# A fused AdaLN transformer block in raw Bass: layernorm and modulation, 16-head attention as a paced four-slot software pipeline, and a gated eight-expert FFN on five hand-synchronised engines

A Trainium2 kernel in raw Bass, reviewed for correctness before it was run.

## The reference

~~~python
import numpy as np
import jax
import jax.numpy as jnp
def _softmax(x, axis=-1):
    return jax.nn.softmax(x, axis=axis)
def _gelu(x):
    return jax.nn.gelu(x, approximate=True)
def _silu(x):
    return jax.nn.silu(x)
def _sigmoid(x):
    return jax.nn.sigmoid(x)
def _layernorm(x, axis=-1, eps=1e-05):
    m = jnp.mean(x, axis=axis, keepdims=True)
    v = jnp.var(x, axis=axis, keepdims=True)
    return (x - m) / jnp.sqrt(v + eps)
def _scatter_add(tgt, idx, src, axis=0):
    return tgt.at[idx].add(src)
def _segment_sum(src, seg, n):
    return jax.ops.segment_sum(src, seg, n)
kernel_name = 'mk_adaln_d1_jaxref_r8_92ca05'
def setup_inputs(seed: int=0):
    np.random.seed(seed)
    _w = jnp.asarray
    def _L0_attn_setup():
        import jax, jax.numpy as jnp
        import numpy as np
        D_MODEL = 128
        NUM_HEADS = 16
        HEAD_DIM = D_MODEL // NUM_HEADS
        key = jax.random.key(seed)
        ks = jax.random.split(key, 5)
        B, S = (1, 512)
        scale = 0.02
        return {'x': jax.random.normal(ks[0], (B, S, D_MODEL), dtype=jnp.float32), 'w_q': jax.random.normal(ks[1], (D_MODEL, D_MODEL), dtype=jnp.float32) * scale, 'w_k': jax.random.normal(ks[2], (D_MODEL, D_MODEL), dtype=jnp.float32) * scale, 'w_v': jax.random.normal(ks[3], (D_MODEL, D_MODEL), dtype=jnp.float32) * scale, 'w_o': jax.random.normal(ks[4], (D_MODEL, D_MODEL), dtype=jnp.float32) * scale}
    _L0_attn_in = _L0_attn_setup()
    def _L0_ffn_setup():
        import jax, jax.numpy as jnp
        import numpy as np
        SL, BS, HS, FF, E, TOPK = (256, 2, 128, 512, 8, 2)
        key = jax.random.key(seed)
        ks = jax.random.split(key, 6)
        T = SL * BS
        x = jax.random.normal(ks[0], (SL, BS, HS), jnp.float32)
        scores = jax.random.uniform(ks[1], (T, E), jnp.float32)
        expert_weights = jax.random.uniform(ks[2], (T, TOPK), jnp.float32)
        expert_indices = jax.random.randint(ks[3], (T, TOPK), 0, E, jnp.int32)
        w1 = jax.random.normal(ks[4], (E, HS, FF), jnp.float32) * (1.0 / np.sqrt(HS))
        w2 = jax.random.normal(ks[5], (E, FF, HS), jnp.float32) * (1.0 / np.sqrt(FF))
        bias = jnp.zeros((HS,), jnp.float32)
        return dict(x=x, scores=scores, expert_weights=expert_weights, expert_indices=expert_indices, w1=w1, w2=w2, bias=bias)
    _L0_ffn_in = _L0_ffn_setup()
    _L0_c = _w((lambda *s: np.random.randn(*s).astype(np.float32) * 0.05)(2, 128))
    _L0_wmod = _w((lambda *s: np.random.randn(*s).astype(np.float32) * 0.05)(128, 6 * 128) * 128 ** (-0.5))
    _d = {'L0_attn_x': _L0_attn_in['x'], 'L0_attn_w_q': _L0_attn_in['w_q'], 'L0_attn_w_k': _L0_attn_in['w_k'], 'L0_attn_w_v': _L0_attn_in['w_v'], 'L0_attn_w_o': _L0_attn_in['w_o'], 'L0_ffn_scores': _L0_ffn_in['scores'], 'L0_ffn_expert_weights': _L0_ffn_in['expert_weights'], 'L0_ffn_expert_indices': _L0_ffn_in['expert_indices'], 'L0_ffn_w1': _L0_ffn_in['w1'], 'L0_ffn_w2': _L0_ffn_in['w2'], 'L0_ffn_bias': _L0_ffn_in['bias'], 'L0_c': _L0_c, 'L0_wmod': _L0_wmod}
    _x0 = _d['L0_attn_x']
    _d['L0_attn_x'] = jax.random.normal(jax.random.fold_in(jax.random.key(seed), 1), (2, 1024, 128), dtype=_x0.dtype)
    del _x0
    return _d
def reference(L0_attn_x, L0_attn_w_q, L0_attn_w_k, L0_attn_w_v, L0_attn_w_o, L0_ffn_scores, L0_ffn_expert_weights, L0_ffn_expert_indices, L0_ffn_w1, L0_ffn_w2, L0_ffn_bias, L0_c, L0_wmod):
    def _L0_attn_ref(x, w_q, w_k, w_v, w_o):
        import jax, jax.numpy as jnp
        import numpy as np
        D_MODEL = 128
        NUM_HEADS = 16
        HEAD_DIM = D_MODEL // NUM_HEADS
        B, S, _ = x.shape
        q = x @ w_q.T
        k = x @ w_k.T
        v = x @ w_v.T
        q = q.reshape(B, S, NUM_HEADS, HEAD_DIM)
        k = k.reshape(B, S, NUM_HEADS, HEAD_DIM)
        v = v.reshape(B, S, NUM_HEADS, HEAD_DIM)
        scale = HEAD_DIM ** (-0.5)
        scores = jnp.einsum('bqhd,bkhd->bhqk', q, k) * scale
        weights = jax.nn.softmax(scores, axis=-1)
        out = jnp.einsum('bhqk,bkhd->bqhd', weights, v)
        concat = out.reshape(B, S, D_MODEL)
        return concat @ w_o.T
    def _L0_ffn_ref(x, scores, expert_weights, expert_indices, w1, w2, bias):
        import jax, jax.numpy as jnp
        import numpy as np
        SL, BS, HS, FF, E, TOPK = (256, 2, 128, 512, 8, 2)
        sl, bs, hs = x.shape
        n_exp = w1.shape[0]
        top_k = expert_indices.shape[-1]
        xf = x.reshape(-1, hs)
        flat_idx = expert_indices.reshape(-1)
        flat_w = expert_weights.reshape(-1)
        order = jnp.argsort(flat_idx)
        tok = order // top_k
        tokens_per_expert = jnp.bincount(flat_idx, length=n_exp).astype(jnp.int32)
        xs = xf[tok]
        h = jax.nn.gelu(jax.lax.ragged_dot(xs, w1, tokens_per_expert), approximate=False)
        ys = jax.lax.ragged_dot(h, w2, tokens_per_expert)
        ys = ys * flat_w[order][:, None]
        out = jnp.zeros_like(xf).at[tok].add(ys)
        return out.reshape(sl, bs, hs) + bias
    x = L0_attn_x
    mod = (_silu(L0_c) @ L0_wmod).reshape(L0_c.shape[0], 6, 1, -1)
    sa, ca, ga, sb, cb, gb = (mod[:, 0], mod[:, 1], mod[:, 2], mod[:, 3], mod[:, 4], mod[:, 5])
    ga = (2 * (ga >= 0) - 1) * jnp.maximum(jnp.abs(ga), 0.25)
    gb = (2 * (gb >= 0) - 1) * jnp.maximum(jnp.abs(gb), 0.25)
    h = _layernorm(x, axis=-1) * (1 + ca) + sa
    x = x + ga * _L0_attn_ref(h, L0_attn_w_q, L0_attn_w_k, L0_attn_w_v, L0_attn_w_o)
    h = _layernorm(x, axis=-1) * (1 + cb) + sb
    x = x + gb * _L0_ffn_ref(h, L0_ffn_scores, L0_ffn_expert_weights, L0_ffn_expert_indices, L0_ffn_w1, L0_ffn_w2, L0_ffn_bias)
    return x
_drawn_inputs = setup_inputs
def setup_inputs(seed=0):
    import zlib
    import numpy as np
    out = dict(_drawn_inputs(seed))
    spreads = {'L0_ffn_bias': (0.0, 0.317)}
    factors = {'L0_attn_w_q': 8.0, 'L0_attn_w_k': 8.0, 'L0_attn_w_v': 8.0, 'L0_attn_w_o': 8.0}
    for name, (base, spread) in spreads.items():
        noise = np.random.default_rng([zlib.crc32(name.encode()), seed]).standard_normal(out[name].shape)
        drawn = base * np.exp(spread * noise) if base else spread * noise
        out[name] = jnp.asarray(drawn.astype(out[name].dtype))
    for name, factor in factors.items():
        out[name] = (out[name] * factor).astype(out[name].dtype)
    return out
~~~

## The kernel

A first version; none has passed the check yet.

The kernel computes the whole block on one core. It splits q and k into three bf16 parts spilled to DRAM as six product terms, so scores run as bf16 matmuls at near-fp32 accuracy. Each unit is four heads by 512 queries. Row scores for the next unit give the maxima while column scores of the current unit are exponentiated; the maximum enters as two extra contraction rows. Values accumulate in four PSUM quadrants with a ones column for the softmax sum. The FFN evaluates all experts on the first 512 tokens with a dense gate, and later tokens only receive the gated bias.

~~~python
from contextlib import ExitStack
import concourse.bass as bass
from concourse import mybir
F32 = mybir.dt.float32
BF16 = mybir.dt.bfloat16
I32 = mybir.dt.int32
ALU = mybir.AluOpType
ACT = mybir.ActivationFunctionType
AX = mybir.AxisListType
P = 128
EPS = 1e-5
def adaln_block(nc, x, w_q, w_k, w_v, w_o, expert_weights, expert_indices, w1, w2, bias, c, wmod, out):
    B, S, D = x.shape
    H, HD = 16, 8
    assert D == P and H * HD == D
    T = B * S
    NT = T // P
    TB = S // P
    CH = 512
    NCH = T // CH
    CT = CH // P
    E, _, FF = w1.shape
    FT, TOPK = expert_indices.shape
    assert FT == CH
    FB = FF // P
    PARTS = 3
    TERMS = 6
    ROWS = TERMS * HD
    MROWS = 2
    HG = 64
    QH = 4
    G = B * H // QH
    HALVES = S // CH
    U = G * HALVES
    SLOTS = 4
    KT = S // P
    VC = HD + 1
    SCALE = float(HD) ** -0.5
    XB = KT * QH
    MT = QH * CT
    PRING = 4
    ctx = ExitStack()
    with ctx:
        def sb(name, shape, dt=F32):
            return ctx.enter_context(nc.sbuf_tensor(name, shape, dt))
        def sem(name):
            return ctx.enter_context(nc.semaphore(name))
        q_rows = nc.dram_tensor("q_rows", [B * H, ROWS, S], BF16).ap()
        k_rows = nc.dram_tensor("k_rows", [B * H, ROWS, S], BF16).ap()
        gate_rows = nc.dram_tensor("gate_rows", [E, FT], F32).ap()
        x_sb = sb("x_sb", [P, NT, D])
        xn = sb("xn", [P, NT, D])
        h_t = sb("h_t", [P, T])
        w_nat = sb("w_nat", [P, 4, D])
        w_t = sb("w_t", [P, 3, D])
        wo_g = sb("wo_g", [P, B, D])
        wo_t = sb("wo_t", [P, B, D])
        wmod_sb = sb("wmod_sb", [P, 6 * D])
        c_sb = sb("c_sb", [B, D])
        c_t = sb("c_t", [P, 5, B])
        mod = sb("mod", [P, 6, B])
        sgn = sb("sgn", [P, 2, B])
        mag = sb("mag", [P, 2, B])
        bias_sb = sb("bias_sb", [P, 1])
        gbb = sb("gbb", [P, B])
        gbb_w = sb("gbb_w", [P, B, P])
        gbb_tok = sb("gbb_tok", [P, B, D])
        ident = sb("ident", [P, P])
        ident_b = sb("ident_b", [P, P], BF16)
        ones = sb("ones", [P, P])
        bn = sb("bn", [P, NT, 6])
        mv = sb("mv", [P, NT, 2])
        ve = sb("ve", [P, NT])
        sd = sb("sd", [P, NT])
        rs = sb("rs", [P, 4, NT])
        split = sb("split", [P, NCH, 2, PARTS, CH], BF16)
        resid = sb("resid", [P, 2, CH])
        v_all = sb("v_all", [P, G, KT, QH, VC])
        v_st = sb("v_st", [P, 2, KT, QH, VC])
        q_buf = [sb(f"q_buf{n}", [P, 2, CH], BF16) for n in range(SLOTS)]
        k_buf = [sb(f"k_buf{n}", [P, 2, S], BF16) for n in range(2)]
        negmax = sb("negmax", [P, 2, CT, 2])
        zeros = sb("zeros", [P, CT, 2])
        mparts = sb("mparts", [P, 2, CT, 2, MROWS], BF16)
        mrow_sb = [sb(f"mrow_sb{n}", [2 * MROWS, CH], BF16) for n in range(2)]
        probs = sb("probs", [P, PRING, QH, CH])
        o_sb = sb("o_sb", [P, CH])
        o_rec = sb("o_rec", [P, CT, QH])
        heads = sb("heads", [P, B, HALVES, CT, D])
        heads_t = sb("heads_t", [P, NCH, CH])
        idx_i = sb("idx_i", [P, CT, TOPK], I32)
        idx_f = sb("idx_f", [P, CT, TOPK])
        ew = sb("ew", [P, CT, TOPK])
        hit = sb("hit", [P, E, CT, TOPK])
        gate = sb("gate", [P, CT, E])
        gate_t = sb("gate_t", [E, FT])
        gate_b = sb("gate_b", [P, E, FT])
        h2_t = sb("h2_t", [P, FT])
        w1_sb = [sb(f"w1_sb{n}", [P, FF]) for n in range(2)]
        w2_sb = [sb(f"w2_sb{n}", [P, FB, D]) for n in range(2)]
        act = sb("act", [P, 2, FT])
        acg = sb("acg", [P, 2, FT])
        y_t = sb("y_t", [P, FT])
        res = sb("res", [P, NT, D])
        ps = ctx.enter_context(nc.psum_tensor("ps", [P, 8, 512], F32))
        row_scores = [ps[:, 0:2, :], ps[:, 2:4, :]]
        col_scores = [ps[:, 4, :], ps[:, 5, :]]
        acc = ps[:, 6, :]
        misc = ps[:, 7, :]
        names = ["c_in", "wts_in", "wmod_in", "small_in", "ident_made", "fills_made",
                 "w_turned", "w_turned_sb", "silu", "mod_mm", "mod_made", "gates_made", "wo_made", "wo_turned",
                 "wo_turned_sb", "stats", "var_ready", "sd_ready", "rstd", "xn_made", "xn_turned", "h_made",
                 "qk_mm", "v_mm", "part_high", "resid_made", "part_mid", "part_low", "v_made", "q_spilled",
                 "k_spilled", "v_staged", "gate_made", "gate_turned", "gate_t_sb", "gate_spilled", "gate_b_in",
                 "gbb_made", "gbb_mm", "gbb_tok_made", "x_biased",
                 "row_mm", "max_done", "max_split", "m_turned", "m_copied", "m_rows_a", "m_rows_b",
                 "col_mm", "exp_done", "value_mm", "acc_copied", "o_turned", "o_rec_made", "o_made",
                 "hd_turned", "hd_sb", "proj_mm", "x1_made", "st2", "var2", "sd2", "rstd2", "xn2", "xn2_turned", "h2_made",
                 "w1_in0", "w1_in1", "w2_in0", "w2_in1", "ff1_mm", "gelu_done", "gated", "ff2_mm", "y_sb", "y_turned",
                 "y_added", "stored"]
        s = {n: sem(n) for n in names}
        x_in = [sem(f"x_in{n}") for n in range(NCH)]
        q_in = [sem(f"q_in{n}") for n in range(SLOTS)]
        v_in = [sem(f"v_in{n}") for n in range(2)]
        k_in = [sem(f"k_in{n}") for n in range(2)]
        block = ctx.enter_context(nc.Block())
        x_rows = x.rearrange("b (t p) d -> p (b t) d", p=P)
        out_rows = out.rearrange("b (t p) d -> p (b t) d", p=P)
        q_write = q_rows.rearrange("(b h) (d t) n -> b (h d) t n", b=B, t=TERMS)
        k_write = k_rows.rearrange("(b h) (d t) n -> b (h d) t n", b=B, t=TERMS)
        def load_q(eng, buf, g, half):
            for par in range(2):
                src = q_rows.rearrange("(g r two) w n -> g two w r n", r=2, two=2)[g, par][:, :, half * CH:(half + 1) * CH]
                eng.dma_start(q_buf[buf][HG * par:HG * par + ROWS, :, :], src).then_inc(q_in[buf], 16)
        def load_k(eng, buf, g):
            for par in range(2):
                src = k_rows.rearrange("(g r two) w n -> g two w r n", r=2, two=2)[g, par]
                eng.dma_start(k_buf[buf][HG * par:HG * par + ROWS, :, :], src).then_inc(k_in[buf], 16)
        def stage_values(eng, buf, g):
            eng.dma_start(v_st[:, buf, :, :, :], v_all[:, g, :, :, :]).then_inc(v_in[buf], 16)
        def send_max_rows(eng, v_next, buf, pair):
            eng.wait_ge(s["m_copied"], 2 * v_next - 1 + pair)
            for par in range(2):
                eng.dma_start(q_buf[buf][HG * par + ROWS:HG * par + ROWS + MROWS, pair, :],
                              mrow_sb[pair][MROWS * par:MROWS * par + MROWS, :]).then_inc(
                                  s["m_rows_b" if pair else "m_rows_a"], 16)
        @block.sync
        def _(sp):
            for n in range(NCH):
                sp.dma_start(x_sb[:, n * CT:(n + 1) * CT, :], x_rows[:, n * CT:(n + 1) * CT, :]).then_inc(x_in[n], 16)
                if n == 0:
                    sp.dma_start(wmod_sb[:, :], wmod).then_inc(s["wmod_in"], 16)
            ew_v = expert_weights.rearrange("(t p) k -> p t k", p=P)
            ei_v = expert_indices.rearrange("(t p) k -> p t k", p=P)
            sp.dma_start(ew[:, :, :], ew_v).then_inc(s["small_in"], 16)
            sp.dma_start(idx_i[:, :, :], ei_v).then_inc(s["small_in"], 16)
            for n in range(NCH):
                b, at = n // HALVES, (n % HALVES) * CH
                sp.wait_ge(s["part_high"], 2 * n + 2)
                sp.wait_ge(s["part_mid"], 2 * n + 2)
                sp.wait_ge(s["part_low"], 2 * n + 2)
                t = 0
                for k in (3, 2, 1):
                    sp.dma_start(q_write[b][:, t:t + k, at:at + CH], split[:, n, 0, 0:k, :]).then_inc(s["q_spilled"], 16)
                    t += k
                t = 0
                for part, k in enumerate((3, 2, 1)):
                    sp.dma_start(k_write[b][:, t:t + k, at:at + CH],
                                 split[:, n, 1, part:part + 1, :].to_broadcast([P, k, CH])).then_inc(s["k_spilled"], 16)
                    t += k
            sp.wait_ge(s["q_spilled"], 48 * NCH)
            sp.wait_ge(s["k_spilled"], 48 * NCH)
            sp.wait_ge(s["fills_made"], 6)
            load_k(sp, 0, 0)
            load_q(sp, 0, 0, 0)
            load_q(sp, 1, 0, 1)
            load_k(sp, 1, 1)
            load_q(sp, 2, 1, 0)
            load_q(sp, 3, 1, 1)
            sp.wait_ge(s["v_made"], NT)
            stage_values(sp, 0, 0)
            stage_values(sp, 1, 1)
            sp.wait_ge(s["gate_t_sb"], 1)
            sp.dma_start(gate_rows[:, :], gate_t[:, :]).then_inc(s["gate_spilled"], 16)
            sp.wait_ge(s["gate_spilled"], 16)
            sp.dma_start(gate_b[:, :, :], gate_rows.rearrange("(o e) t -> o e t", o=1).to_broadcast([P, E, FT])).then_inc(s["gate_b_in"], 16)
            send_max_rows(sp, 1, 0, 0)
            send_max_rows(sp, 1, 0, 1)
            def slots(i, last):
                for t in range(SLOTS):
                    u = i * SLOTS + t
                    if not (last and t == SLOTS - 1):
                        send_max_rows(sp, u + 2, (t + 1) % SLOTS, 0)
                        send_max_rows(sp, u + 2, (t + 1) % SLOTS, 1)
                    if not last:
                        sp.wait_ge(s["col_mm"], (u + 1) * XB)
                        load_q(sp, t, i * 2 + t // 2 + 2, t % 2)
                        if t % 2 == 1:
                            load_k(sp, t // 2, i * 2 + t // 2 + 2)
                            sp.wait_ge(s["value_mm"], PRING + KT * (u + 1))
                            stage_values(sp, t // 2, i * 2 + t // 2 + 2)
            with sp.Fori(0, U // SLOTS - 1) as i:
                slots(i, False)
            slots(U // SLOTS - 1, True)
            w1_v = w1.rearrange("e k f -> k e f")
            w2_v = w2.rearrange("e (b p) d -> p e b d", p=P)
            for n in range(2):
                sp.dma_start(w1_sb[n][:, :], w1_v[:, n, :]).then_inc(s[f"w1_in{n}"], 16)
                sp.dma_start(w2_sb[n][:, :, :], w2_v[:, n, :, :]).then_inc(s[f"w2_in{n}"], 16)
            for n in range(1, NCH):
                sp.wait_ge(s["x1_made"], (n + 1) * CT)
                sp.dma_start(out_rows[:, n * CT:(n + 1) * CT, :], res[:, n * CT:(n + 1) * CT, :]).then_inc(s["stored"], 16)
            with sp.Fori(0, E // 2 - 1) as i:
                for n in range(2):
                    sp.wait_ge(s["ff1_mm"], (i * 2 + n + 1) * FB)
                    sp.dma_start(w1_sb[n][:, :], w1_v[:, i * 2 + n + 2, :]).then_inc(s[f"w1_in{n}"], 16)
                    sp.wait_ge(s["ff2_mm"], (i * 2 + n + 1) * FB)
                    sp.dma_start(w2_sb[n][:, :, :], w2_v[:, i * 2 + n + 2, :, :]).then_inc(s[f"w2_in{n}"], 16)
            sp.wait_ge(s["y_added"], CT)
            sp.dma_start(out_rows[:, 0:CT, :], res[:, 0:CT, :]).then_inc(s["stored"], 16)
            sp.wait_ge(s["stored"], 16 * NCH)
        @block.gpsimd
        def _(pool):
            pool.memset(ident[:, :], 0.0).then_inc(s["fills_made"], 1)
            pool.wait_ge(s["fills_made"], 1)
            pool.affine_select(out=ident[:, :], in_=ident[:, :], compare_op=ALU.not_equal, fill=1.0, base=0,
                               pattern=[[-1, P]], channel_multiplier=1).then_inc(s["ident_made"], 1)
            pool.wait_ge(s["ident_made"], 1)
            pool.tensor_copy(ident_b[:, :], ident[:, :]).then_inc(s["ident_made"], 1)
            pool.memset(ones[:, :], 1.0).then_inc(s["fills_made"], 1)
            pool.memset(v_all[:, :, :, :, :], 1.0).then_inc(s["fills_made"], 1)
            pool.memset(k_buf[0][:, :, :], 1.0).then_inc(s["fills_made"], 1)
            pool.memset(k_buf[1][:, :, :], 1.0).then_inc(s["fills_made"], 1)
            pool.memset(zeros[:, :, :], 0.0).then_inc(s["fills_made"], 1)
            for n in range(2 * NCH):
                pool.wait_ge(s["part_mid"], n + 1)
                pool.tensor_tensor(split[:, n // 2, n % 2, 2, :], resid[:, n % 2, :], split[:, n // 2, n % 2, 1, :],
                                   ALU.subtract).then_inc(s["part_low"], 1)
            pool.wait_ge(s["gbb_tok_made"], 1)
            pool.wait_ge(s["xn_made"], NT)
            for n in range(CT, NT):
                pool.tensor_tensor(x_sb[:, n, :], x_sb[:, n, :], gbb_tok[:, n // TB, :], ALU.add).then_inc(s["x_biased"], 1)
            def split_max(v_next):
                for pair in range(2):
                    pool.wait_ge(s["max_done"], 2 + MT * (v_next - 1) + (pair + 1) * MT // 2)
                    pool.tensor_tensor(mparts[:, pair, :, :, 0], negmax[:, pair, :, :], zeros[:, :, :],
                                       ALU.add).then_inc(s["max_split"], 1)
                    pool.wait_ge(s["max_split"], 4 * v_next - 3 + 2 * pair)
                    pool.tensor_tensor(mparts[:, pair, :, :, 1], negmax[:, pair, :, :], mparts[:, pair, :, :, 0],
                                       ALU.subtract).then_inc(s["max_split"], 1)
            pool.wait_ge(s["fills_made"], 6)
            split_max(1)
            def slots(i, last):
                for t in range(SLOTS):
                    u = i * SLOTS + t
                    if not (last and t == SLOTS - 1):
                        split_max(u + 2)
            with pool.Fori(0, U // SLOTS - 1) as i:
                slots(i, False)
            slots(U // SLOTS - 1, True)
        @block.scalar
        def _(ac):
            ac.dma_start(c_sb[:, :], c).then_inc(s["c_in"], 16)
            for n, w in enumerate((w_q, w_k, w_v, w_o)):
                ac.dma_start(w_nat[:, n, :], w).then_inc(s["wts_in"], 16)
            ac.dma_start(bias_sb[:, :], bias.rearrange("(p o) -> p o", o=1)).then_inc(s["small_in"], 16)
            ac.wait_ge(s["w_turned"], 1)
            ac.activation(c_t[:, 0, :], ps[:, 0, 384:384 + B], ACT.Exp, scale=-1.0).then_inc(s["silu"], 1)
            ac.activation(w_t[:, :, :], ps[:, 0, 0:384].rearrange("p (n d) -> p n d", n=3), ACT.Copy).then_inc(s["w_turned_sb"], 1)
            for b in range(B):
                ac.wait_ge(s["var_ready"], b + 1)
                ac.activation(sd[:, b * TB:(b + 1) * TB], ve[:, b * TB:(b + 1) * TB], ACT.Sqrt).then_inc(s["sd_ready"], 1)
            ac.wait_ge(s["mod_made"], 2)
            for n in range(NCH):
                b = n // HALVES
                ac.wait_ge(s["xn_turned"], n + 1)
                ac.activation(h_t[:, n * CH:(n + 1) * CH], ps[:, 2 + n % 2, :], ACT.Identity,
                              bias=mod[:, 0, b:b + 1], scale=mod[:, 1, b:b + 1]).then_inc(s["h_made"], 1)
                for w in range(2):
                    ac.wait_ge(s["qk_mm"], 2 * n + w + 1)
                    ac.activation(split[:, n, w, 0, :], ps[:, 4 + w, :], ACT.Copy).then_inc(s["part_high"], 1)
                ac.wait_ge(s["fills_made"], 3)
                ac.wait_ge(s["v_mm"], n + 1)
                for t in range(CT):
                    tile = n * CT + t
                    ac.activation(v_all[:, (tile // TB) * (G // B):(tile // TB + 1) * (G // B), tile % TB, :, 0:HD],
                                  ps[:, 6, t * P:(t + 1) * P].rearrange("p (q j d) -> p q j d", q=G // B, j=QH),
                                  ACT.Copy).then_inc(s["v_made"], 1)
                for w in range(2):
                    ac.wait_ge(s["resid_made"], 2 * n + w + 1)
                    ac.activation(split[:, n, w, 1, :], resid[:, w, :], ACT.Copy).then_inc(s["part_mid"], 1)
            ac.wait_ge(s["gbb_made"], B + 1)
            ac.wait_ge(s["gbb_mm"], B)
            ac.activation(gbb_tok[:, :, :], ps[:, 1, 0:B * D].rearrange("p (b d) -> p b d", b=B), ACT.Copy).then_inc(s["gbb_tok_made"], 1)
            ac.wait_ge(s["wo_turned"], 1)
            ac.activation(wo_t[:, :, :], ps[:, 7, 0:B * D].rearrange("p (b d) -> p b d", b=B), ACT.Copy).then_inc(s["exp_done"], 2)
            def copy_max(pair, v_next):
                ac.wait_ge(s["m_turned"], 2 * v_next - 1 + pair)
                ac.activation(mrow_sb[pair][:, :], misc_b[0:2 * MROWS, :], ACT.Copy).then_inc(s["m_copied"], 1)
            def copy_acc(u_next):
                ac.wait_ge(s["value_mm"], PRING + KT * u_next)
                ac.activation(o_sb[:, :], acc, ACT.Copy).then_inc(s["acc_copied"], 1)
            misc_b = misc.bitcast(BF16)[:, 0:CH]
            copy_max(0, 1)
            copy_max(1, 1)
            def slots(i, last):
                for t in range(SLOTS):
                    u = i * SLOTS + t
                    for n in range(XB):
                        kt, j = n // QH, n % QH
                        if j == 0:
                            ac.wait_ge(s["value_mm"], KT * u + kt + 1)
                        ac.wait_ge(s["col_mm"], XB * u + n + 1)
                        ac.activation(probs[:, kt % PRING, j, :], col_scores[n % 2], ACT.Exp,
                                      scale=SCALE).then_inc(s["exp_done"], 1)
                        if n == ACC_AFTER and t > 0:
                            copy_acc(u)
                        if not (last and t == SLOTS - 1):
                            if n == MA_AFTER + 1:
                                copy_max(0, u + 2)
                            if n == MB_AFTER + 1:
                                copy_max(1, u + 2)
                copy_acc((i + 1) * SLOTS)
            with ac.Fori(0, U // SLOTS - 1) as i:
                slots(i, False)
            slots(U // SLOTS - 1, True)
            for n in range(NCH):
                ac.wait_ge(s["hd_turned"], n + 1)
                ac.activation(heads_t[:, n, :], ps[:, 4 + n % 2, :], ACT.Copy).then_inc(s["hd_sb"], 1)
            ac.wait_ge(s["var2"], 1)
            ac.activation(sd[:, 0:CT], ve[:, 0:CT], ACT.Sqrt).then_inc(s["sd2"], 1)
            ac.wait_ge(s["xn2_turned"], 1)
            ac.activation(h2_t[:, :], ps[:, 6, :], ACT.Identity, bias=mod[:, 3, 0:1], scale=mod[:, 4, 0:1]).then_inc(s["h2_made"], 1)
            def gelus(i):
                for n in range(2 * FB):
                    g = i * 2 * FB + n
                    ac.wait_ge(s["ff1_mm"], g + 1)
                    ac.wait_ge(s["gated"], g + 1)
                    ac.activation(act[:, n % 2, :], ps[:, n % 2, :], ACT.Gelu).then_inc(s["gelu_done"], 1)
            with ac.Fori(0, E // 2) as i:
                gelus(i)
            ac.wait_ge(s["ff2_mm"], E * FB)
            ac.activation(y_t[:, :], ps[:, 2, :], ACT.Identity, bias=gbb[:, 0:1], scale=mod[:, 5, 0:1]).then_inc(s["y_sb"], 1)
        @block.vector
        def _(ve_):
            v = ve_
            def rstd_chain(a, b, ready_sem, ready, count, chain_sem):
                v.wait_ge(ready_sem, ready)
                v.reciprocal(rs[:, 0, a:b], sd[:, a:b]).then_inc(chain_sem, 1)
                v.wait_ge(chain_sem, count + 1)
                v.tensor_tensor(rs[:, 1, a:b], rs[:, 0, a:b], rs[:, 0, a:b], ALU.mult).then_inc(chain_sem, 1)
                v.wait_ge(chain_sem, count + 2)
                v.tensor_tensor(rs[:, 2, a:b], rs[:, 1, a:b], ve[:, a:b], ALU.mult).then_inc(chain_sem, 1)
                v.wait_ge(chain_sem, count + 3)
                v.tensor_scalar(rs[:, 1, a:b], rs[:, 2, a:b], -0.5, 1.5, ALU.mult, ALU.add).then_inc(chain_sem, 1)
                v.wait_ge(chain_sem, count + 4)
                v.tensor_tensor(rs[:, 3, a:b], rs[:, 0, a:b], rs[:, 1, a:b], ALU.mult).then_inc(chain_sem, 1)
                v.wait_ge(chain_sem, count + 5)
            v.wait_ge(s["silu"], 1)
            v.tensor_scalar(c_t[:, 1, :], c_t[:, 0, :], 1.0, None, ALU.add).then_inc(s["silu"], 1)
            v.wait_ge(s["silu"], 2)
            v.reciprocal(c_t[:, 2, :], c_t[:, 1, :]).then_inc(s["silu"], 1)
            v.wait_ge(s["silu"], 3)
            v.wait_ge(s["w_turned_sb"], 1)
            v.tensor_tensor(c_t[:, 3, :], ps[:, 0, 384:384 + B], c_t[:, 2, :], ALU.mult).then_inc(s["silu"], 1)
            v.wait_ge(s["mod_mm"], 1)
            v.tensor_copy(mod[:, :, :], ps[:, 1, 0:6 * B].rearrange("p (n b) -> p n b", n=6)).then_inc(s["mod_made"], 1)
            v.wait_ge(s["mod_made"], 1)
            v.tensor_scalar(mod[:, 1:5:3, :], mod[:, 1:5:3, :], 1.0, None, ALU.add).then_inc(s["mod_made"], 1)
            done = 0
            for b in range(B):
                for t in range(TB):
                    n = b * TB + t
                    if t % CT == 0:
                        v.wait_ge(x_in[n // CT], 16)
                    v.bn_stats(bn[:, n, :], x_sb[:, n, :]).then_inc(s["stats"], 1)
                    done += 1
                for t in range(TB):
                    n = b * TB + t
                    v.wait_ge(s["stats"], done - TB + t + 1)
                    v.bn_aggr(mv[:, n, :], bn[:, n, :]).then_inc(s["stats"], 1)
                done += TB
                v.wait_ge(s["stats"], done)
                v.tensor_scalar(ve[:, b * TB:(b + 1) * TB], mv[:, b * TB:(b + 1) * TB, 1], EPS, None, ALU.add).then_inc(s["var_ready"], 1)
                rstd_chain(b * TB, (b + 1) * TB, s["sd_ready"], b + 1, 5 * b, s["rstd"])
                for t in range(TB):
                    n = b * TB + t
                    v.tensor_scalar(xn[:, n, :], x_sb[:, n, :], mv[:, n, 0:1], rs[:, 3, n:n + 1],
                                    ALU.subtract, ALU.mult).then_inc(s["xn_made"], 1)
            v.tensor_scalar(sgn[:, :, :], mod[:, 2:6:3, :], 0.0, 2.0, ALU.is_ge, ALU.mult).then_inc(s["gates_made"], 1)
            v.scalar_tensor_tensor(out=mag[:, :, :], in0=mod[:, 2:6:3, :], scalar=-1.0, in1=mod[:, 2:6:3, :],
                                   op0=ALU.mult, op1=ALU.max).then_inc(s["gates_made"], 1)
            v.wait_ge(s["gates_made"], 2)
            v.tensor_scalar(mag[:, :, :], mag[:, :, :], 0.25, None, ALU.max).then_inc(s["gates_made"], 1)
            v.wait_ge(s["gates_made"], 3)
            v.scalar_tensor_tensor(out=mod[:, 2:6:3, :], in0=sgn[:, :, :], scalar=-1.0, in1=mag[:, :, :],
                                   op0=ALU.add, op1=ALU.mult).then_inc(s["gates_made"], 1)
            v.wait_ge(s["gates_made"], 4)
            v.wait_ge(s["wts_in"], 64)
            for b in range(B):
                v.tensor_scalar(wo_g[:, b, :], w_nat[:, 3, :], mod[:, 2, b:b + 1], None, ALU.mult).then_inc(s["wo_made"], 1)
            v.wait_ge(s["small_in"], 48)
            v.tensor_scalar(gbb[:, :], mod[:, 5, :], bias_sb[:, 0:1], None, ALU.mult).then_inc(s["gbb_made"], 1)
            v.wait_ge(s["gbb_made"], 1)
            v.wait_ge(s["fills_made"], 2)
            for b in range(B):
                v.tensor_scalar(gbb_w[:, b, :], ones[:, :], gbb[:, b:b + 1], None, ALU.mult).then_inc(s["gbb_made"], 1)
            for n in range(2 * NCH):
                v.wait_ge(s["part_high"], n + 1)
                if n >= 2:
                    v.wait_ge(s["part_low"], n - 1)
                v.tensor_tensor(resid[:, n % 2, :], ps[:, 4 + n % 2, :], split[:, n // 2, n % 2, 0, :],
                                ALU.subtract).then_inc(s["resid_made"], 1)
            v.tensor_copy(idx_f[:, :, :], idx_i[:, :, :]).then_inc(s["gate_made"], 1)
            v.wait_ge(s["gate_made"], 1)
            for e in range(E):
                v.scalar_tensor_tensor(out=hit[:, e, :, :], in0=idx_f[:, :, :], scalar=float(e), in1=ew[:, :, :],
                                       op0=ALU.is_equal, op1=ALU.mult).then_inc(s["gate_made"], 1)
            v.wait_ge(s["gate_made"], 1 + E)
            v.tensor_reduce(gate[:, :, :].rearrange("p t e -> p e t"), hit[:, :, :, :], AX.X, ALU.add).then_inc(s["gate_made"], 1)
            v.wait_ge(s["gate_turned"], 1)
            v.tensor_copy(gate_t[:, :], ps[0:E, 0, :]).then_inc(s["gate_t_sb"], 1)
            v.wait_ge(s["v_made"], NT)
            v.memset(acc, 0.0).then_inc(s["value_mm"], PRING)
            v.wait_ge(s["gate_t_sb"], 1)
            v.tensor_copy(o_rec[:, 0, 0:1], ones[:, 0:1]).then_inc(s["max_done"], 2)
            def row_max(v_next, m):
                v.wait_ge(s["row_mm"], MT * (v_next - 1) + m + 1)
                j, t = m // CT, m % CT
                v.tensor_reduce(negmax[:, j // 2, t, j % 2:j % 2 + 1], row_scores[m % 2].rearrange("p a k -> p (a k)"),
                                AX.X, ALU.max, negate=True).then_inc(s["max_done"], 1)
            def normalise(u_next, b, quad, half):
                o = misc.rearrange("p (t j w) -> p t j w", t=CT, j=QH)
                v.wait_ge(s["o_turned"], u_next)
                v.reciprocal(o_rec[:, :, :], o[:, :, :, HD]).then_inc(s["o_rec_made"], 1)
                v.wait_ge(s["o_rec_made"], u_next)
                v.tensor_tensor(heads[:, b, half, :, bass.ds(quad * QH * HD, QH * HD)].rearrange("p t (j d) -> p t j d", j=QH), o[:, :, :, 0:HD],
                                o_rec[:, :, :].rearrange("p t (j o) -> p t j o", o=1).to_broadcast([P, CT, QH, HD]),
                                ALU.mult).then_inc(s["o_made"], 1)
            for m in range(MT):
                row_max(1, m)
            def slots(i, last):
                for t in range(SLOTS):
                    u = i * SLOTS + t
                    for m in range(MT):
                        if not (last and t == SLOTS - 1):
                            row_max(u + 2, m)
                        if m == NORM_AFTER and t > 0:
                            normalise(u, i // 2, i % 2 * 2 + (t - 1) // 2, (t - 1) % 2)
                normalise((i + 1) * SLOTS, i // 2, i % 2 * 2 + 1, 1)
            with v.Fori(0, U // SLOTS - 1) as i:
                slots(i, False)
            slots(U // SLOTS - 1, True)
            for n in range(NCH):
                v.wait_ge(s["proj_mm"], n + 1)
                if n == 1:
                    v.wait_ge(s["x_biased"], NT - CT)
                for t in range(CT):
                    v.tensor_tensor(res[:, n * CT + t, :], ps[:, n % 2, t * P:(t + 1) * P], x_sb[:, n * CT + t, :],
                                    ALU.add).then_inc(s["x1_made"], 1)
                if n == 0:
                    for t in range(CT):
                        v.wait_ge(s["x1_made"], t + 1)
                        v.bn_stats(bn[:, t, :], res[:, t, :]).then_inc(s["st2"], 1)
                    for t in range(CT):
                        v.wait_ge(s["st2"], t + 1)
                        v.bn_aggr(mv[:, t, :], bn[:, t, :]).then_inc(s["st2"], 1)
                    v.wait_ge(s["st2"], 2 * CT)
                    v.tensor_scalar(ve[:, 0:CT], mv[:, 0:CT, 1], EPS, None, ALU.add).then_inc(s["var2"], 1)
                    rstd_chain(0, CT, s["sd2"], 1, 0, s["rstd2"])
                    for t in range(CT):
                        v.tensor_scalar(xn[:, t, :], res[:, t, :], mv[:, t, 0:1], rs[:, 3, t:t + 1],
                                        ALU.subtract, ALU.mult).then_inc(s["xn2"], 1)
            v.wait_ge(s["gate_b_in"], 16)
            v.tensor_copy(o_rec[:, 0, 0:1], ones[:, 0:1]).then_inc(s["gated"], 2)
            def gates(i):
                for n in range(2 * FB):
                    g = i * 2 * FB + n
                    v.wait_ge(s["gelu_done"], g + 1)
                    v.tensor_tensor(acg[:, n % 2, :], act[:, n % 2, :], gate_b[:, i * 2 + n // FB, :], ALU.mult).then_inc(s["gated"], 1)
            with v.Fori(0, E // 2) as i:
                gates(i)
            v.wait_ge(s["y_turned"], 1)
            for t in range(CT):
                v.tensor_tensor(res[:, t, :], ps[:, 3, t * P:(t + 1) * P], res[:, t, :], ALU.add).then_inc(s["y_added"], 1)
        @block.tensor
        def _(pe):
            pe.wait_ge(s["ident_made"], 2)
            pe.wait_ge(s["wts_in"], 64)
            pe.wait_ge(s["c_in"], 16)
            for n in range(3):
                pe.transpose(ps[:, 0, n * P:(n + 1) * P], w_nat[:, n, :], ident[:, :])
            pe.transpose(ps[:, 0, 384:384 + B], c_sb[:, :], ident[0:B, 0:B]).then_inc(s["w_turned"], 1)
            pe.wait_ge(s["silu"], 4)
            pe.wait_ge(s["wmod_in"], 16)
            for n in range(6):
                mm = pe.matmul(ps[:, 1, n * B:(n + 1) * B], wmod_sb[:, n * D:(n + 1) * D], c_t[:, 3, :], start=True, stop=True)
            mm.then_inc(s["mod_mm"], 1)
            pe.wait_ge(s["w_turned_sb"], 1)
            def turn_xn(n):
                for t in range(CT):
                    pe.wait_ge(s["xn_made"], n * CT + t + 1)
                    mm = pe.transpose(ps[:, 2 + n % 2, t * P:(t + 1) * P], xn[:, n * CT + t, :], ident[:, :])
                mm.then_inc(s["xn_turned"], 1)
            turn_xn(0)
            for n in range(NCH):
                if n + 1 < NCH:
                    if n >= 1:
                        pe.wait_ge(s["h_made"], n)
                    turn_xn(n + 1)
                pe.wait_ge(s["h_made"], n + 1)
                for w in range(2):
                    if n >= 1:
                        pe.wait_ge(s["resid_made"], 2 * n - 1 + w)
                    pe.matmul(ps[:, 4 + w, :], w_t[:, w, :], h_t[:, n * CH:(n + 1) * CH], start=True, stop=True).then_inc(s["qk_mm"], 1)
                if n >= 1:
                    pe.wait_ge(s["v_made"], n * CT)
                for t in range(CT):
                    mm = pe.matmul(ps[:, 6, t * P:(t + 1) * P], h_t[:, (n * CT + t) * P:(n * CT + t + 1) * P], w_t[:, 2, :],
                                   start=True, stop=True)
                mm.then_inc(s["v_mm"], 1)
            pe.wait_ge(s["gbb_made"], 1 + B)
            for b in range(B):
                pe.matmul(ps[:, 1, b * D:(b + 1) * D], gbb_w[:, b, :], ident[:, :], start=True, stop=True).then_inc(s["gbb_mm"], 1)
            pe.wait_ge(s["wo_made"], B)
            for b in range(B):
                mm = pe.transpose(ps[:, 7, b * D:(b + 1) * D], wo_g[:, b, :], ident[:, :])
            mm.then_inc(s["wo_turned"], 1)
            pe.wait_ge(s["gate_made"], 2 + E)
            for t in range(CT):
                mm = pe.transpose(ps[0:E, 0, t * P:(t + 1) * P], gate[:, t, :], ident[:, :])
            mm.then_inc(s["gate_turned"], 1)
            pe.wait_ge(s["exp_done"], 2)
            pe.wait_ge(s["h_made"], NCH)
            pe.wait_ge(s["value_mm"], PRING)
            misc_b = misc.bitcast(BF16)[:, 0:CH]
            def row_tile(v_next, buf, kbuf, m, first):
                j, t = m // CT, m % CT
                r = HG * (j % 2)
                if m == 0:
                    pe.wait_ge(*q_ready(v_next, buf))
                    if first is not None:
                        pe.wait_ge(k_in[kbuf], first)
                pe.wait_ge(s["max_done"], MT * (v_next - 1) + m + 1)
                for a in range(S // 512):
                    mm = pe.matmul(row_scores[m % 2][:, a, :], q_buf[buf][r:r + ROWS, j // 2, t * P:(t + 1) * P],
                                   k_buf[kbuf][r:r + ROWS, j // 2, a * 512:(a + 1) * 512], start=True, stop=True)
                mm.then_inc(s["row_mm"], 1)
            def turn_max(v_next, pair):
                pe.wait_ge(s["max_split"], 4 * v_next - 2 + 2 * pair)
                for t in range(CT):
                    mm = pe.transpose(misc_b[0:2 * MROWS, t * P:(t + 1) * P],
                                      mparts[:, pair, t, :, :].rearrange("p j w -> p (j w)"), ident_b[:, :])
                mm.then_inc(s["m_turned"], 1)
            def turn_out(u_next):
                pe.wait_ge(s["acc_copied"], u_next)
                for t in range(CT):
                    mm = pe.transpose(misc[:, t * P:(t + 1) * P], o_sb[:, t * P:(t + 1) * P], ident[:, :])
                mm.then_inc(s["o_turned"], 1)
            def q_ready(v_next, buf):
                return q_in[buf], q_count[0]
            q_count = [32]
            k_first = 32
            for m in range(MT):
                row_tile(1, 0, 0, m, k_first if m == 0 else None)
            turn_max(1, 0)
            pe.wait_ge(s["m_copied"], 1)
            turn_max(1, 1)
            def slots(i, last):
                for t in range(SLOTS):
                    u = i * SLOTS + t
                    more = not (last and t == SLOTS - 1)
                    nb = (t + 1) % SLOTS
                    q_count[0] = 32 * (i + 1) if t < SLOTS - 1 else 32 * (i + 2)
                    new_k = None
                    if nb % 2 == 0:
                        new_k = 32 * (i + 1) if t < SLOTS - 1 else 32 * (i + 2)
                    m = 0
                    for n in range(XB):
                        kt, j = n // QH, n % QH
                        r = HG * (j % 2)
                        if n == 0:
                            pe.wait_ge(s["m_rows_a"], 32 * (u + 1))
                        if n == 2:
                            pe.wait_ge(s["m_rows_b"], 32 * (u + 1))
                        pe.wait_ge(s["exp_done"], XB * u + n + 1)
                        pe.matmul(col_scores[n % 2], k_buf[t // 2][r:r + ROWS + MROWS, j // 2, kt * P:(kt + 1) * P],
                                  q_buf[t][r:r + ROWS + MROWS, j // 2, :], start=True, stop=True).then_inc(s["col_mm"], 1)
                        while more and m < MT and m * ROW_PACE <= n * 10:
                            row_tile(u + 2, nb, nb // 2, m, new_k)
                            m += 1
                        if n % QH == 1 and kt >= 1:
                            value_tile_at(u, t, i, kt - 1)
                        if n == TURN_OUT_AFTER and t > 0:
                            pe.wait_ge(s["m_copied"], 2 * (u + 1))
                            turn_out(u)
                        if more and n == MA_AFTER:
                            if t > 0:
                                pe.wait_ge(s["o_made"], u)
                            turn_max(u + 2, 0)
                        if more and n == MB_AFTER:
                            pe.wait_ge(s["m_copied"], 2 * (u + 1) + 1)
                            turn_max(u + 2, 1)
                    value_tile_at(u, t, i, KT - 1)
                    if t == SLOTS - 1:
                        if more:
                            pe.wait_ge(s["m_copied"], 2 * (u + 2))
                        else:
                            pe.wait_ge(s["o_made"], u)
                        turn_out(u + 1)
                        pe.wait_ge(s["o_made"], u + 1)
            def value_tile_at(u, t, i, kt):
                pe.wait_ge(s["exp_done"], 2 + XB * u + QH * (kt + 1))
                if kt == 0:
                    if t % 2 == 0:
                        pe.wait_ge(v_in[t // 2], 16 * (i + 1))
                    if t > 0:
                        pe.wait_ge(s["acc_copied"], u)
                for j in range(QH):
                    mm = pe.matmul(acc[32 * j:32 * j + VC, :], v_st[:, t // 2, kt, j, :], probs[:, kt % PRING, j, :],
                                   start=(kt == 0), stop=(kt == KT - 1))
                mm.then_inc(s["value_mm"], 1)
            with pe.Fori(0, U // SLOTS - 1) as i:
                slots(i, False)
            slots(U // SLOTS - 1, True)
            def turn_heads(n):
                b, half = n // HALVES, n % HALVES
                if n >= 2:
                    pe.wait_ge(s["hd_sb"], n - 1)
                for t in range(CT):
                    mm = pe.transpose(ps[:, 4 + n % 2, t * P:(t + 1) * P], heads[:, b, half, t, :],
                                      ident[:, :])
                mm.then_inc(s["hd_turned"], 1)
            turn_heads(0)
            for n in range(NCH):
                if n + 1 < NCH:
                    turn_heads(n + 1)
                pe.wait_ge(s["hd_sb"], n + 1)
                if n >= 2:
                    pe.wait_ge(s["x1_made"], (n - 1) * CT)
                for t in range(CT):
                    mm = pe.matmul(ps[:, n % 2, t * P:(t + 1) * P], heads_t[:, n, t * P:(t + 1) * P], wo_t[:, n // HALVES, :],
                                   start=True, stop=True)
                mm.then_inc(s["proj_mm"], 1)
            for t in range(CT):
                pe.wait_ge(s["xn2"], t + 1)
                mm = pe.transpose(ps[:, 6, t * P:(t + 1) * P], xn[:, t, :], ident[:, :])
            mm.then_inc(s["xn2_turned"], 1)
            pe.wait_ge(s["h2_made"], 1)
            pe.wait_ge(s["x1_made"], NT)
            def ff1(i, n, count):
                if n % FB == 0:
                    pe.wait_ge(s[f"w1_in{n // FB}"], 16 * (i + 1))
                pe.matmul(ps[:, n % 2, :], w1_sb[n // FB][:, (n % FB) * P:(n % FB + 1) * P], h2_t[:, :],
                          start=True, stop=True).then_inc(s["ff1_mm"], 1)
            def ff2(i, n, start, stop):
                if n % FB == 0:
                    pe.wait_ge(s[f"w2_in{n // FB}"], 16 * (i + 1))
                pe.wait_ge(s["gated"], i * 2 * FB + n + 3)
                pe.matmul(ps[:, 2, :], w2_sb[n // FB][:, n % FB, :], acg[:, n % 2, :], start=start, stop=stop,
                          skip_group_check=True).then_inc(s["ff2_mm"], 1)
            def experts(i, first, last):
                for n in range(2 * FB):
                    if not (last and n == 2 * FB - 1):
                        if n + 1 < 2 * FB:
                            ff1(i, n + 1, None)
                        else:
                            ff1(i + 1, 0, None)
                    ff2(i, n, first and n == 0, last and n == 2 * FB - 1)
            ff1(0, 0, None)
            experts(0, True, False)
            with pe.Fori(1, E // 2 - 1) as i:
                experts(i, False, False)
            experts(E // 2 - 1, False, True)
            pe.wait_ge(s["y_sb"], 1)
            for t in range(CT):
                mm = pe.transpose(ps[:, 3, t * P:(t + 1) * P], y_t[:, t * P:(t + 1) * P], ident[:, :])
            mm.then_inc(s["y_turned"], 1)
ACC_AFTER = 3
TURN_OUT_AFTER = 8
NORM_AFTER = 6
MA_AFTER = 18
MB_AFTER = 29
ROW_PACE = 16
_INS = ["L0_attn_x", "L0_attn_w_q", "L0_attn_w_k", "L0_attn_w_v", "L0_attn_w_o", "L0_ffn_expert_weights",
        "L0_ffn_expert_indices", "L0_ffn_w1", "L0_ffn_w2", "L0_ffn_bias", "L0_c", "L0_wmod"]
def kernel(**inputs):
    import numpy as _np
    import concourse.bacc as _bacc
    from concourse import mybir as _mybir
    from concourse.bass_utils import run_bass_kernel_spmd as _run
    nc = _bacc.Bacc("TRN2", target_bir_lowering=False, num_devices=1)
    arrays, args = {}, []
    for name in _INS:
        a = _np.ascontiguousarray(inputs[name])
        arrays[f"in_{name}_dram"] = a
        args.append(nc.dram_tensor(f"in_{name}_dram", a.shape, _mybir.dt.from_np(a.dtype), kind="ExternalInput").ap())
    out = nc.dram_tensor("out_dram", inputs["L0_attn_x"].shape, _mybir.dt.float32, kind="ExternalOutput").ap()
    adaln_block(nc, *args, out)
    r = _run(nc, [arrays], core_ids=[0])
    return r.results[0]["out_dram"]
~~~

## The check

The check is the build for the chip, then a run in the instruction-level simulator with its race detector on. The run must end, and the outputs must be finite and agree with the reference within bounds. The ways it can end:

A. it passes
B. a data race: two accesses to the same memory (SBUF, PSUM or DRAM) that nothing orders, a PSUM bank conflict among them
C. a semaphore race: a wait that different increments can meet, or an increment or clear that is not ordered with a wait and can change what the wait sees
D. deadlock or hang: instructions wait on each other for ever, whether the build finds the cycle, the simulator stops, or the run times out
E. NaN or inf turns up in an output or on the way
F. wrong values: finite, but they differ from the reference by more than the check allows
G. a read of memory that was never written or still holds another tile's data, or an access out of bounds
H. the build refuses the kernel: no space, an operand or instruction that the hardware rules do not allow, or a check of the builder such as low-precision accumulation
I. the chip stops the program with an error

## The review, before the run

Sizes: U=16 units, XB=32 column tiles, MT=16 row tiles and KT=8 value tiles per unit. SBUF totals about 196 KB per partition, under the roughly 208 KiB usable. There are 90 semaphores.

**Row scores, banks 0-3.** `max_done` is seeded with 2. PE's wait for `MT * (v_next - 1) + m + 1` therefore means that row_max m-2 has freed the buffer. The seed follows the `gate_t` copy out of bank 0. Bank 1's `gbb_tok` read precedes `wo_t` on ScalarE, and PE waits for `exp_done` 2. This relies on in-order ScalarE completion. Safe.

**Column scores, banks 4/5.** The seed of 2 on `exp_done` makes `XB * u + n + 1` mean that exp n-2 is finished. Bank 4 always takes row group 0 and bank 5 always row group 64.

**probs ring.** ScalarE waits for `KT * u + kt + 1` against a seed of 4, so value tile kt-4 is done. Total `value_mm` is 132, which matches the last `copy_acc(16)`.

**acc, bank 6.** The memset waits for all 16 `v_made`, so unused rows hold zeros. The four `start=(kt == 0)` groups sit in separate quadrants. By the Trainium skill's PSUM page a start clears only its bank and quadrants, so they do not disturb each other. Value tile 0 waits for `acc_copied` u; for t=0 the previous `turn_out` has already waited.

**misc, bank 7.** Order in unit u:
- `m_copied` 2(u+1), then `turn_out` at n=8.
- VectorE normalises after row 6, which PE issues at n=10.
- PE waits for `o_made` at n=18, then `turn_max` pair 0.
- Pair 1 follows at n=29, after `m_copied` 2(u+1)+1.

Row 7 is issued at n=12 and row 15 at n=24, so both maxima exist in time and no cycle forms. At t=3 PE waits for `m_copied` 2(u+2), `acc_copied` and `o_made`. The last unit skips the maxima and waits for `o_made` u. Totals are 32 `m_copied` and 16 `o_turned`.

**q_buf, k_buf, v_st.** Reloads wait for `col_mm` (u+1)*32 or `value_mm` 4+8(u+1). Each q and k load is two DMAs, awaited at multiples of 32. Groups `i * 2 + t // 2 + 2` reach 7 of 8. Max rows land on partitions 48-49 and 112-113, disjoint from `load_q`. The matching k rows keep the 1.0 memset.

**mrow_sb, negmax, mparts.** PE waits for `m_rows_a` at n=0 and `m_rows_b` at n=2. Pair 1 of `negmax` is rewritten only from m=8, at n=13. Safe.

**Spill.** SP waits for 192 on both counters before loading. Terms are q0,q1,q2,q0,q1,q0 against k0,k0,k0,k1,k1,k2, the six leading products.

**Prologue.** `resid` reuse waits for `part_low`, which implies `part_mid`. Bank 4/5 reuse waits for `resid_made`. Same-engine read-after-write chains carry waits. `small_in` 48 and `wts_in` 64 are full totals.

**FFN.** `gated` has a seed of 2. ff1(g) follows ff2(g-2) on PE, so `acg` is free. w1 and w2 reloads wait on counts of 4 per expert; PE's trips 0, 1-2 and 3 match SP's three reloads. Bank 2 accumulates over the loop with `skip_group_check=True`.

**Numerics.** rstd gets a Newton step. An error in the split max is common to a query's numerator and sum, so it cancels. Bias reaches tokens below 512 through `y_t` and the rest through `x_biased` (12 tiles). Gates are clamped before use. No VectorE operation takes two PSUM tensors, and GpSimd touches no PSUM.

**Least trust.** The seeds are compute increments above one: `then_inc(s["value_mm"], PRING)` and three of 2. The skill's overview speaks of compute semaphores incrementing by 1, so a strict builder could refuse them. Next are the fp32 matmul outputs at partition 96 and the four open groups in `acc`. The tensor page lists 96 as a legal column tile. Many runtime wait expressions also depend on register lowering.

A 0.58, B 0.12, C 0.03, D 0.04, E 0.02, F 0.06, G 0.03, H 0.11, I 0.01

Forecast: A.

## The result

The version passed the check.

## Why

The run ended, raised no race and agreed with the reference. The fragile hand-offs below are closed by counted waits, some of them together with the order of one engine's own instructions. No other try is shown, so the slips below are argued from the code and were not run.

**Seeds.** Four semaphores start above zero so that one formula serves the first pass too.
- `exp_done` starts at 2. For column tile N, counted over all units, `pe.wait_ge(s["exp_done"], XB * u + n + 1)` asks for N+1, which means exp N-2 has left that bank. A seed of 3 would let PE overwrite a bank still being read.
- `value_mm` starts at 4 on the memset of `acc`. Value tile G-4 brings it to G+1, exactly what ScalarE waits for before refilling `probs[:, kt % PRING, j, :]`.
- `max_done` and `gated` start at 2 and work the same way over two buffers.

The build accepted increments of 2 and 4 from compute instructions.

**Bank 7 (`misc`).** It alternates between output transposes and two pairs of maxima.
- Before `turn_out` at n=8, PE waits for `m_copied` 2(u+1), so pair 1 is out.
- Before pair 0 at n=18, it waits for `o_made` u.
- Before pair 1 at n=29, it waits for one more `m_copied`.
- Unit 0 has neither of the first two, because both are under `t > 0`. There, `pe.wait_ge(s["m_rows_b"], 32 * (u + 1))` closes it: SP sends those rows only after `m_copied` reaches 2.

**Pacing and cycles.** The rule `m * ROW_PACE <= n * 10` issues row 7 at n=12 and row 15 at n=24, ahead of the turns at 18 and 29. With `MA_AFTER` at 11, `turn_max` would stand before row 7 in PE's own order, yet would need that row's maximum: a hang. VectorE normalises between row_max 6 and row_max 7. Row 9, issued at n=15, needs row_max 7, so `turn_out` must come earlier, and n=8 does. At n=15 the row tile stands first in the code and PE would wait for a normalise that needs the later `turn_out`.

**Maximum rows.** `mrow_sb`, `mparts` and `negmax` are single copies per pair. Unit u+1's rows start only after PE's wait on `m_rows_a` at n=0; its pair-1 rows start at n=13, after `m_rows_b` at n=2. Those totals prove the earlier copies, transposes and splits are finished. Without these waits, column matmuls could read `q_buf` before its maximum rows arrive, and ScalarE could rewrite `mrow_sb` while a DMA still reads it. `negmax` is held a second time: PE's earlier `turn_max` has already waited on `max_split` for both splits of each pair.

**Reloads.** q and k wait for `col_mm` (u+1)*32 and v for `value_mm` 4+8(u+1). Each q or k load is two DMAs, and PE waits for multiples of 32, so half a load never passes.

**acc.** Four accumulation groups are open together at partitions 0, 32, 64 and 96. Each start flag touches only its own quadrant. Packing two heads into one quadrant would have let one start clear the other's bits.

**FFN.** ff1(g) follows ff2(g-2) on PE, and ff2(g-2) has waited for gate g-2. This frees the score bank, `act` and `acg` together.

**Numerics.** Three bf16 parts give the six leading products. The split maximum is shared by numerator and sum. Gate clamping precedes every use.

The pass does not tell how near the error was to its bound, or which waits are redundant. Some orders rest on in-order completion within one engine, such as the `gbb_tok` read before the `wo_t` copy. The detector accepted them, but no run isolates them.

## On a chip

The Trainium skill's "ScalarE: Activation LUTs" says Exp, Sqrt and Gelu are piecewise cubic fits, with `exp` measured up to 165 ULP off. A simulator pass leaves open whether real engine and DMA timing exposes an order the detector took as given; nothing shown settles that.

## The review in hindsight

The forecast was right. What decided it was counting each seeded semaphore against its buffer depth, for example "ScalarE waits for `KT * u + kt + 1` against a seed of 4, so value tile kt-4 is done", and then placing rows 7 and 15 at n=12 and n=24 to rule out a cycle around bank 7.

Its least trusted place, the seeds above one, was no obstacle: the build took them. The fp32 outputs at partition 96 and the runtime wait expressions also went through.

One real gap: "Order in unit u" is given as if it held for every unit, but the waits at n=8 and on `o_made` at n=18 are under `t > 0`. The t=3 remark covers the later units with t=0, but not unit 0. The line `pe.wait_ge(s["m_rows_b"], 32 * (u + 1))` closes that case; the review cites that wait for `mrow_sb` and should have named it here too. Likewise, "the previous `turn_out` has already waited" does not describe the first unit's `acc`, where PE's wait on `value_mm` for `PRING` does the work.

## What to carry to other kernels

In a hand-synchronised ring, write the wait as "item N needs item N minus depth" and, where the wait for item N asks for N+1, check that the seed equals the depth; then check the first unit apart, because waits under a `t > 0` test vanish there. When work is interleaved by fixed positions, list the position at which each producer is issued and require it to come before the same engine's wait on its result. For several PSUM groups open at once, give each its own bank or 32-partition quadrant.
